# A change to a kernel

A Trainium2 kernel in raw Bass. Each change is traced through the code before it is run; then its result is given, and at the end why.

## The inputs

From the reference program:

~~~python
kernel_name = 'mk_perceiver_d2_seqx_r8_da69f1'
~~~

The reference program's inputs, by name, type and shape:

~~~text
x: float32 [2, 128, 128]
ctx_1024: float32 [2, 2048, 128]
mask_Bx1xSxS2_ff0: float32 [2, 1, 128, 2048]
L0_xattn_wq: float32 [128, 16, 8]
L0_xattn_wk: float32 [128, 16, 8]
L0_xattn_wv: float32 [128, 16, 8]
L0_xattn_wo: float32 [16, 8, 128]
L0_attn_W_dq: float32 [64, 128]
L0_attn_W_uq: float32 [128, 64]
L0_attn_W_dkv: float32 [64, 128]
L0_attn_W_uk: float32 [128, 64]
L0_attn_W_uv: float32 [128, 64]
L0_attn_W_o: float32 [128, 128]
L0_ffn_W: float32 [8, 128, 128]
L0_ffn_b: float32 [8, 128]
L0_ffn_logits: float32 [8]
L0_ffn_u: float32 [8]
L1_xattn_Wq: float32 [128, 128]
L1_xattn_Wk: float32 [128, 128]
L1_xattn_Wv: float32 [128, 128]
L1_xattn_Wo: float32 [128, 128]
L1_xattn_bo: float32 [128]
L1_attn_attn_w: float32 [384, 128]
L1_attn_attn_b: float32 [384]
L1_attn_out_w: float32 [128, 128]
L1_attn_out_b: float32 [128]
L1_ffn_router_weight: float32 [16, 128]
L1_ffn_e_bias: float32 [16]
L1_ffn_gate_w: float32 [16, 64, 128]
L1_ffn_up_w: float32 [16, 64, 128]
L1_ffn_down_w: float32 [16, 128, 64]
L1_ffn_sh_gate_w: float32 [128, 128]
L1_ffn_sh_up_w: float32 [128, 128]
L1_ffn_sh_down_w: float32 [128, 128]
~~~

## The kernel

This version passes the check below. Parts that the changes do not touch are left out, as marked.

~~~python
from contextlib import ExitStack
import numpy as np
import concourse.bass as bass
from concourse import mybir
F32 = mybir.dt.float32
BF16 = mybir.dt.bfloat16
U16 = mybir.dt.uint16
U32 = mybir.dt.uint32
I32 = mybir.dt.int32
ALU = mybir.AluOpType
ACT = mybir.ActivationFunctionType
AX = mybir.AxisListType
P = 128
B = 2
H = 16
HD = P // H
SK = 2048
NP = H // 2
NN = NP * B
# ... lines 20 to 27 left out
HOFF = 64
# ... lines 29 to 32 left out
NORMS = ("n0", "n1a", "n1b", "n2a", "n2b", "n3a", "n3b", "n4a", "n4b", "n5")
HALVES = dict(n1a=(0,), n1b=(1,), n2a=(0,), n2b=(1,), n3a=(0,), n3b=(1,), n4a=(0,), n4b=(1,))
# ... lines 35 to 44 left out
SCALE = float(HD) ** -0.5
# ... lines 46 to 52 left out
PK_B = dict(w_oT=0, w_uv=128, w_uk=192, wk1=256, wv1=384, wq1=512, wo1=640, aq=768, ak=896, av=1024,
            aoT=1152, router=1280, hsel=1296, qsel=1300, sel_o=1304, bq=1432, bk=1433,
# ... lines 55 to 61 left out
PK_M = dict(gate=0, up=1152, down=2304)
PK_M_W = 3456
K1_BANK = (0, 1, 2, 3)
S_BANK = ((0, 1, 2, 3), (4, 5, 6, 7))
# ... lines 66 to 72 stand in the diff
FOLDS = (0, 1, 2)
RING_BANK = (4, 5, 6)
def ring_slots():
    slots = {}
    for l in range(2):
        last = [(l, "q", 0)]
        for n in range(NN):
            for k in range(4):
                if k == 3 and n + 1 < NN:
                    last.append((l, "q", n + 1))
                last += [(l, "b", n, 2 * k), (l, "b", n, 2 * k + 1)]
                if k == 1 and n in FOLDS and l == 0:
# ... lines 85 to 91 stand in the diff
        first = len(slots)
        slots.update({key: (first + i, RING_BANK[i % 3]) for i, key in enumerate(last)})
    return slots
SLOT = ring_slots()
def perceiver_kernel(nc, packA, packB, packC, packR, packM, ffnW, ffnb, mask, ctxT, selq_d, selk_d, rep_d, cm_d, out):
    with ExitStack() as ctx:
# ... lines 98 to 100 left out
        def S(name):
            if name not in sems:
                sems[name] = ctx.enter_context(nc.semaphore(name))
            return sems[name]
# ... lines 105 to 122 left out
        q_rows = sb("q_rows", [P, NP, B * P], BF16)
# ... lines 124 to 130 left out
        o_all = sb("o_all", [P, NP, P])
        o_rec = sb("o_rec", [P, P])
        oT = sb("oT", [P, B * P])
        x = wA[:, 0:B * P].rearrange("p (b d) -> p b d", b=B)
        st = sb("st", [P, B, 6])
        mv = sb("mv", [P, B, 2])
        ve = sb("ve", [P, B])
        mhalf = sb("mhalf", [P, B])
        y0 = sb("y0", [P, B])
        yt = sb("yt", [P, B])
        rstd = sb("rstd", [P, B])
        xn = sb("xn", [P, B, P])
# ... lines 143 to 145 left out
        kexp = halves[:, :, 0:4 * P].rearrange("p b (j k) -> p b j k", j=4)
# ... lines 147 to 152 left out
        k_s = sb("k_s", [P, B, P])
        bq_s = sb("bq_s", [P, 1])
# ... lines 155 to 161 left out
        xo, ol_sb = att[:, 0, :], attT
# ... lines 163 to 168 left out
        gum = sb("gum", [1, 64])
        gidx = sb("gidx", [1, 8], U32)
        wsel = sb("wsel", [P, P])
        bsel = sb("bsel", [P, P])
        biases = sb("biases", [P, 3, P])
# ... lines 174 to 199 left out
        def B_(k, w=P):
            return wB[:, PK_B[k]:PK_B[k] + w]
# ... lines 202 to 207 left out
        sel_o = B_("sel_o", 128)
        WK = [A_("wk0"), B_("wk1")]
        WV = [A_("wv0"), B_("wv1")]
        WQ = [A_("wq0"), B_("wq1")]
        WO = [A_("wo0"), B_("wo1")]
        o_sums, l_sums = bank[:, 6, 2 * P:3 * P], bank[:, 6, 3 * P:4 * P]
        x_out = bank[:, 6, P:2 * P]
        def norms(ph):
            return NORMS.index(ph) + 1
        def turns(ph):
            return sum(p not in ("n1a", "n4a") for p in NORMS[:NORMS.index(ph) + 1])
        def rows_of(ph, b):
            return sum(len(HALVES.get(p, (0, 1))) for p in NORMS[:NORMS.index(ph)]) + HALVES.get(ph, (0, 1)).index(b) + 1
        def span(ph):
            bs = HALVES.get(ph, (0, 1))
            return slice(bs[0], bs[-1] + 1)
        def slot_no(*key):
            return SLOT[key][0] + 1
# ... lines 226 to 243 left out
        def _(sp):
# ... lines 245 to 254 left out
            def store_k(l, b, half):
                sp.wait_ge(S("k_low"), 8 * l + 4 * b + 2 * half + 2)
                t = half * SK // 2
                for kp in range(PARTS):
                    first = K_BASE[kp] // HD
                    dst = kscr[l, b, first:first + K_TIMES[kp], :, :, t:t + SK // 2].rearrange("s h d t -> (h d) s t")
                    src = kparts[:, kp, b * SK + t:b * SK + t + SK // 2].unsqueeze(1)
                    sp.dma_start(dst, src.to_broadcast([P, K_TIMES[kp], SK // 2])).then_inc(S(f"k_stored{b}"), 16)
# ... lines 263 to 265 left out
            def cross_k(l, n):
                if n % NP == (l == 0 and n < NP):
                    sp.wait_ge(S(f"k_stored{n // NP}"), 16 * STORES * (l + 1))
                if l or n >= U:
                    g = NN * l + n - U
                    sp.wait_ge(S("slot_full"), slot_no(g // NN, "b", g % NN, 7))
                load_k(l, n % NP, n // NP, n % U)
# ... lines 273 to 285 left out
            sp.dma_start(biases[:, :, :].rearrange("p k d -> p (k d)"),
                         packR[0:1, PK_R["bo1"]:PK_R["bo1"] + 3 * P].to_broadcast([P, 3 * P])).then_inc(S("in_bias"), 16)
            for n in range(8, NN):
# ... lines 289 to 292 left out
            sp.wait_ge(S("idx"), 1)
            idx = sp.value_load(gidx[0:1, 0:1], min_val=0, max_val=7)
            sp.dma_start(wsel[:, :], ffnW[bass.ds(idx, 1), :, :]).then_inc(S("in_sel"), 16)
            sp.dma_start(bsel[:, :], ffnb[bass.ds(idx, 1), :].to_broadcast([P, P])).then_inc(S("in_sel"), 16)
# ... lines 297 to 303 left out
            for n in range(8, NN):
# ... lines 305 to 309 left out
        def _(pool):
# ... lines 311 to 314 left out
            def norm(ph):
                r = span(ph)
                pool.wait_ge(S("norm_var"), norms(ph))
                pool.tensor_tensor(y0[:, r], ve[:, r], mhalf[:, r], ALU.pow).then_inc(S("norm_y0"), 1)
            def clear_v(b):
                pool.wait_ge(S("pv_done"), 4 * NP * (b + 1))
                pool.memset(v32[:, b, :, :], 0.0).then_inc(S("v32_zero"), 1)
                pool.wait_ge(S("v32_zero"), b + 1)
                pool.memset(v32[:, b, :, HD:HD + 1], 1.0).then_inc(S("v32_ones"), 1)
            def expand_q(l, b):
# ... lines 325 to 339 stand in the diff
                    .then_inc(S("v_biased"), 1)
            def prep_k(l, c):
                pool.wait_ge(S("k_mid"), 4 * l + c + 1)
                cols = slice(c * 512, (c + 1) * 512)
                pool.tensor_tensor(kparts[:, 2, cols], k_rest[c][:, :], kparts[:, 1, cols], ALU.subtract) \
                    .then_inc(S("k_low"), 1)
            def split_q():
                q = slice(P, 2 * P)
                pool.wait_ge(S("q_full"), 2)
                pool.tensor_tensor(q_rest[:, q], q_rest[:, q], q_parts[:, 0, q], ALU.subtract).then_inc(S("q_pool"), 1)
# ... lines 350 to 352 left out
                pool.tensor_tensor(q_parts[:, 2, q], q_rest[:, q], q_parts[:, 1, q], ALU.subtract) \
                    .then_inc(S("q_split2"), 1)
            def split_k(l, i):
                cols = slice((4 + i) * 512, (5 + i) * 512)
# ... lines 357 to 363 left out
                pool.tensor_tensor(k_rest[i][:, :], s_sb[:, i, :], kparts[:, 0, cols], ALU.subtract) \
# ... lines 365 to 368 left out
                pool.tensor_tensor(kparts[:, 2, cols], k_rest[i][:, :], kparts[:, 1, cols], ALU.subtract) \
                    .then_inc(S("k_low"), 1)
            def cross(l):
                g0 = NN * l
                for i in range(4 - K_LATE[l]):
                    split_k(l, i)
                for n in range(NN):
# ... lines 376 to 378 left out
                    if g >= 2:
                        pool.wait_ge(S("slot_full"), slot_no((g - 2) // NN, "q", (g - 2) % NN))
                    pool.tensor_copy(m3[:, :, HR], negm[n % 2][:, :]).then_inc(S("m_high"), 1)
                    pool.wait_ge(S("m_high"), g + 1)
                    pool.tensor_tensor(m3[:, :, HR + 1], negm[n % 2][:, :], m3[:, :, HR], ALU.subtract) \
                        .then_inc(S("m_rows"), 1)
                    if n < K_LATE[l]:
# ... lines 386 to 397 stand in the diff
            pool.tensor_copy(ident_b[:, :], ident).then_inc(S("idents"), 1)
            for c in range(4):
                prep_k(0, c)
            pool.wait_ge(S("m_zero"), 2)
            cross(0)
            for c in range(4):
                prep_k(1, c)
# ... lines 405 to 416 left out
            for f in range(2):
                pool.wait_ge(S("f_inner"), f + 1)
                pool.wait_ge(S("f_weight"), 1)
                pool.tensor_tensor(f_h[:, f, :], f_h[:, f, :], f_c[:, f, :], ALU.mult).then_inc(S("f_scaled"), 1)
        @block.scalar
        def _(act):
# ... lines 423 to 425 left out
            def link(ins):
                chain[0] += 1
                ins.then_inc(S("act_link"), 1)
                act.wait_ge(S("act_link"), chain[0])
            def copy(dst, src, scale=1.0):
                return act.activation(dst, src, ACT.Copy, scale=scale)
            def prep_k(l, c):
                act.wait_ge(S("k_proj"), 4 * l + c + 1)
                if l and c == 0:
                    act.wait_ge(S("k_stored0"), 16 * STORES)
                copy(kparts[:, 0, c * 512:(c + 1) * 512], bank[:, k_bank(l, c), :]).then_inc(S("k_high"), 1)
# ... lines 437 to 447 left out
            def half_q(l, b, src):
                if l:
                    act.wait_ge(S("bq_s"), 1)
                    return act.activation(q_s[:, b, :], src, ACT.Identity, bias=bq_s[:, :], scale=SCALE)
                return copy(q_s[:, b, :], src, SCALE)
            def half_k(l, b, src):
                if l:
                    return act.activation(k_s[:, b, :], src, ACT.Identity, bias=B_("bk", 1))
                return copy(k_s[:, b, :], src)
# ... lines 457 to 459 left out
            def query(l):
                act.wait_ge(S("q_proj"), l + 1)
                copy(q_parts[:, 0, :], bank[:, 1, 0:256], SCALE).then_inc(S("q_high"), 1)
# ... lines 463 to 466 left out
            def cross(l):
                g0 = NN * l
                def put_qe(n):
                    act.wait_ge(S("slot_full"), slot_no(l, "q", n))
                    copy(q_exp[n % 2][:, :], slot_bank(l, "q", n)[:, 0:P]).then_inc(S("slot_free"), 1)
                def take_o(first, end):
                    act.wait_ge(S("pv_done"), 4 * (g0 + end))
                    if first >= NP:
                        act.wait_ge(S("slot_full"), slot_no(l, "sums", 0))
                    elif l:
                        act.wait_ge(S("o_summed"), l)
                    a, w = first % NP, end - first
                    copy(o_all[:, a:a + w, :], bank[:, 7, first % 4 * P:(first % 4 + w) * P]
                         .rearrange("p (u q) -> p u q", q=P)).then_inc(S("o_taken"), 1)
                def take_sums():
                    act.wait_ge(S("slot_full"), slot_no(l, "sums", 0))
                    if l:
                        act.wait_ge(S("o_first"), l)
                    copy(ol_sb[:, :], slot_bank(l, "sums", 0)[:, 0:2 * P]).then_inc(S("slot_free"), 1)
                def exp_unit(n, j):
                    act.wait_ge(S("slot_full"), slot_no(l, "b", n, j))
                    if j % 2 == 0 and 4 * (g0 + n) + j // 2 >= 2:
                        act.wait_ge(S("pv_done"), 4 * (g0 + n) + j // 2 - 1)
                    act.activation(probs[:, j % 4, :], slot_bank(l, "b", n, j), ACT.Exp).then_inc(S("slot_free"), 1)
                def take_x(n):
                    act.wait_ge(S("slot_full"), slot_no(l, "x", n))
# ... lines 493 to 503 stand in the diff
                    last.then_inc(S("slot_free"), 1)
                def take_pieces(n):
                    act.wait_ge(S("slot_full"), slot_no(l, "piece", n))
                    copy(q_rows[:, n:n + 2, P:2 * P], slot_bank(l, "piece", n)[:, 0:2 * P]
                         .rearrange("p (i q) -> p i q", i=2)).then_inc(S("slot_free"), 1)
                def take_fold(n):
                    act.wait_ge(S("slot_full"), slot_no(l, "fold", n))
# ... lines 511 to 514 left out
                        last = copy(w_g[:, :], made[:, 2 * P:3 * P])
                    elif n == 1:
                        copy(k_effT[:, :], made[0:64, 0:P])
                        last = copy(wv_eff[:, :], made[:, P:2 * P])
# ... lines 519 to 525 stand in the diff
                        prep_v(0, 4 + i)
                else:
                    act.wait_ge(S("q_proj"), 3)
                    copy(q_parts[:, 0, P:2 * P], x_out, SCALE).then_inc(S("q_full"), 1)
                    copy(q_rest[:, P:2 * P], x_out, SCALE).then_inc(S("q_full"), 1)
# ... lines 531 to 533 left out
                for n in range(NN):
                    for j in range(8):
                        if j == 6 and n + 1 < NN:
                            put_qe(n + 1)
                        exp_unit(n, j)
                        if j == 1 and n in TAKES:
                            take_o(*TAKES[n])
                        if j == 3 and n in FOLDS and l == 0:
# ... lines 542 to 548 stand in the diff
                        if l == 0 and (n, j) in k1_after:
                            prep_k(1, k1_after[n, j])
                take_o(NN - 1, NN)
            def self_attention(l):
                def exp_fill(b):
                    act.wait_ge(S("s_neg"), 2 * l + b + 1)
                    act.activation(e_fill[:, b, :].rearrange("p (g j) -> p g j", g=4),
                                   s_max_of(b), ACT.Exp,
                                   bias=B_("fill", 1)).then_inc(S("e_fill"), 1)
# ... lines 558 to 567 left out
                half_k(l, 1, bank[:, 4, 0:P]).then_inc(S("k_s"), 1)
# ... lines 569 to 589 left out
            link(act.activation(gum[:, 0:8], R_("u", 8), ACT.Ln))
            act.activation(gum[:, 8:16], gum[:, 0:8], ACT.Ln, scale=-1.0).then_inc(S("gum_ln"), 1)
            act.wait_ge(S("gum_shift"), 1)
            act.activation(gum[:, 24:32], gum[:, 16:24], ACT.Exp).then_inc(S("gum_exp"), 1)
            act.wait_ge(S("gum_sum"), 1)
            act.activation(gum[:, 33:34], gum[:, 32:33], ACT.Ln).then_inc(S("gum_lse"), 1)
            act.wait_ge(S("gum_lse"), 1)
            act.activation(gum[:, 62:63], gum[:, 33:34], ACT.Exp, scale=-1.0)
            for c in range(3):
                prep_k(0, c)
            norm("n0")
            prep_k(0, 3)
# ... lines 602 to 635 left out
            copy(q_parts[:, 0, 0:P], bank[:, 1, 0:P], SCALE).then_inc(S("q_high"), 1)
# ... lines 637 to 659 left out
        def _(dve):
            chain = [0]
            def link(ins):
                chain[0] += 1
                ins.then_inc(S("dve_link"), 1)
                dve.wait_ge(S("dve_link"), chain[0])
# ... lines 666 to 674 left out
            def stats(b):
                link(V.bn_stats(st[:, b, :], x[:, b, :]))
                link(V.bn_aggr(mv[:, b, :], st[:, b, :]))
            def variance(ph):
                r = span(ph)
                V.tensor_scalar(ve[:, r], mv[:, r, 1], EPS, None, ALU.add).then_inc(S("norm_var"), 1)
            def rows(ph):
                bs, r = HALVES.get(ph, (0, 1)), span(ph)
                dve.wait_ge(S("norm_y0"), norms(ph))
                for b in bs:
                    last = V.scalar_tensor_tensor(yt[:, b:b + 1], y0[:, b:b + 1], ve[:, b:b + 1], y0[:, b:b + 1],
                                                  ALU.mult, ALU.mult)
                link(last)
                link(V.scalar_tensor_tensor(rstd[:, r], yt[:, r], -3.0, y0[:, r], ALU.add, ALU.mult))
                for b in bs:
                    V.tensor_scalar(xn[:, b, :], x[:, b, :], mv[:, b, 0:1], rstd[:, b:b + 1],
                                    ALU.subtract, ALU.mult).then_inc(S("norm_xn"), 1)
            def norm(ph, before=None):
                for b in range(B):
                    last = V.bn_stats(st[:, b, :], x[:, b, :])
                link(last)
                for b in range(B):
                    last = V.bn_aggr(mv[:, b, :], st[:, b, :])
                link(last)
                variance(ph)
                if before:
                    before()
                rows(ph)
# ... lines 703 to 723 stand in the diff
                dve.wait_ge(S("k_high"), k + 1)
                V.tensor_tensor(k_rest[c][:, :], bank[:, k_bank(l, c), :], kparts[:, 0, cols], ALU.subtract) \
                    .then_inc(S("k_rest1"), 1)
                if l or c < 2:
                    dve.wait_ge(S("k_rest1"), k + 1)
                    V.tensor_copy(kparts[:, 1, cols], k_rest[c][:, :]).then_inc(S("k_mid"), 1)
            def query(l):
                q = slice(0, P if l else 2 * P)
                dve.wait_ge(S("q_high"), l + 1)
                link(V.scalar_tensor_tensor(q_rest[:, q], bank[:, 1, q], SCALE, q_parts[:, 0, q],
                                            ALU.mult, ALU.subtract))
# ... lines 735 to 747 stand in the diff
                              bank[:, Q_BANK[k], :].rearrange("p (i q) -> p i q", i=2)).then_inc(S("q_rows2"), 1)
            def cross(l):
                g0 = NN * l
                def maxima(n, w):
                    dve.wait_ge(S("a_done"), 4 * (g0 + n) + w + 1)
                    V.tensor_reduce(mx[n % 2][:, w, :], bank[:, 2 * (w % 2):2 * (w % 2) + 2, :], AX.X, ALU.max) \
                        .then_inc(S("max_done"), 1)
                def negate(n):
                    dve.wait_ge(S("max_done"), 4 * (g0 + n + 1))
# ... lines 757 to 762 left out
                    V.tensor_copy(q_rows[:, 4:8, 0:P].rearrange("p (g i) q -> p g i q", g=2),
                                  bank[:, 4:6, 0:2 * P].rearrange("p g (i q) -> p g i q", i=2)).then_inc(S("q_rows2"), 1)
                for w in range(4):
                    maxima(0, w)
# ... lines 767 to 801 stand in the diff
                        dve.wait_ge(S("sa_done"), 2 * l + b + 1)
                    if l == 0 and b == 0 and i == 0:
                        dve.wait_ge(S("neg_zero"), 1)
                    last = V.tensor_reduce(s_max_of(b)[:, 2 * i:2 * i + 2, :],
                                           bank[:, S_BANK[b][2 * i]:S_BANK[b][2 * i] + 2, :].rearrange("p g (j k) -> p g j k", j=4),
                                           AX.X, ALU.max, negate=True)
                    if l and i:
                        link(last)
                        last = V.tensor_scalar(s_max_of(b), s_max_of(b), B_("nfill", 1), None, ALU.min)
                    if i:
                        last.then_inc(S("s_neg"), 1)
                def finish(b):
                    if l:
# ... lines 815 to 818 left out
                        link(V.tensor_tensor(o_fill[:, b, :, :], suf,
                                             e_fill[:, b, :].unsqueeze(2).to_broadcast([P, H, VW]), ALU.mult))
                    dve.wait_ge(S("o_back"), 2 * l + b + 1)
                    o = bank[:, BACK_BANK[b], :].rearrange("p (h w) -> p h w", w=VP)
                    if l:
                        link(V.tensor_tensor(o_fill[:, b, :, :], o_fill[:, b, :, :], o[:, :, 0:VW], ALU.add))
                        o = o_fill[:, b, :, :]
                    link(V.reciprocal(s_rec[:, b, :], o[:, :, HD]))
                    V.tensor_tensor(att[:, b, :].rearrange("p (h d) -> p h d", h=H), o[:, :, 0:HD],
                                    s_rec[:, b, :].unsqueeze(2).to_broadcast([P, H, HD]), ALU.mult) \
# ... lines 829 to 833 left out
                stats(1)
                variance(ph)
                rows(ph)
                s_max(0, 1)
                expand_k(l, 1)
# ... lines 839 to 842 left out
                if within:
                    dve.wait_ge(S("norm_xn"), rows_of(ph, 1))
# ... lines 845 to 849 left out
                if l == 0:
                    link(V.tensor_tensor(x[:, 0, :], att[:, 0, :], x[:, 0, :], ALU.add))
                    stats(0)
                    variance("n2a")
                finish(1)
                dve.wait_ge(S("att"), 2 * l + 2)
                if l == 0:
                    rows("n2a")
                    link(V.tensor_tensor(x[:, 1, :], att[:, 1, :], x[:, 1, :], ALU.add))
                    stats(1)
                    variance("n2b")
                else:
                    for b in range(B):
                        dve.wait_ge(S("att_out"), b + 1)
                        link(V.tensor_tensor(x[:, b, :], bank[:, PV_BANK[b], 0:P], x[:, b, :], ALU.add))
                        stats(b)
            dve.wait_ge(S("in_R"), 16)
            link(V.tensor_reduce(gum[:, 34:35], R_("logits", 8), AX.X, ALU.max))
            V.tensor_scalar(gum[:, 16:24], R_("logits", 8), gum[:, 34:35], None, ALU.subtract) \
                .then_inc(S("gum_shift"), 1)
            def gum_sum():
                dve.wait_ge(S("gum_exp"), 1)
                V.tensor_reduce(gum[:, 32:33], gum[:, 24:32], AX.X, ALU.add).then_inc(S("gum_sum"), 1)
            dve.wait_ge(S("in_A"), 16)
            norm("n0", gum_sum)
            for c in range(4):
                prep_k(0, c)
            query(0)
            dve.wait_ge(S("in_mask0"), 16)
            V.tensor_scalar(s_sb[:, 4:8, :].rearrange("p w n -> p (w n)"), mask_s[:, 0, :], 0.0, None, ALU.not_equal,
                            ALU.add, accum_out=flag_f[:, 0:1])
            dve.wait_ge(S("in_mask1"), 16)
            V.tensor_scalar(probs[:, 2:4, :].rearrange("p w n -> p (w n)"), mask_s[:, 1, 0:SK // 2], 0.0, None,
                            ALU.not_equal, ALU.add, accum_out=flag_f[:, 3:4])
# ... lines 884 to 890 left out
            def add_bias(bias, ready):
                ready()
                link(V.tensor_tensor(x[:, :, :], x[:, :, :], bias.unsqueeze(1).to_broadcast([P, B, P]), ALU.add))
            self_attention(0)
            def add_choice(ph, b):
                dve.wait_ge(S("norm_xn"), rows_of(ph, b))
                link(V.tensor_tensor(x[:, b, :], x[:, b, :], bsel[:, :], ALU.add))
            def add_ff(b):
                dve.wait_ge(S("ff_out"), b + 1)
                link(V.tensor_tensor(x[:, b, :], bank[:, (1, 4)[b], 0:P], x[:, b, :], ALU.add))
                stats(b)
                variance(("n3a", "n3b")[b])
# ... lines 903 to 905 left out
            rows("n2b")
            add_choice("n2b", 1)
            rows("n3a")
            add_ff(1)
            query(1)
            rows("n3b")
            dve.wait_ge(S("norm_xn"), rows_of("n3b", 1))
            cross(1)
            self_attention(1, lambda: add_bias(biases[:, 2, :], lambda: None))
            variance("n5")
            rows("n5")
            dve.wait_ge(S("r_exp"), 1)
            link(V.tensor_scalar(r_e[:, :, :], r_e[:, :, :], 1.0, None, ALU.add))
            link(V.reciprocal(r_sc[:, :, :], r_e[:, :, :]))
            V.tensor_tensor(r_scb[:, :, :], r_sc[:, :, :],
                            bank[:, 1, 64:64 + E].unsqueeze(1).to_broadcast([P, B, E]), ALU.add).then_inc(S("r_biased"), 1)
            dve.wait_ge(S("r_biased"), 1)
            g4 = r_scb[:, :, :].rearrange("p b (g k) -> p (b g) k", k=4)
            V.tensor_tensor(r_six[:, :, 0:3], g4[:, :, 0:3], g4[:, :, 1:4], ALU.add)
            V.tensor_tensor(r_six[:, :, 3:5], g4[:, :, 0:2], g4[:, :, 2:4], ALU.add)
            link(V.tensor_tensor(r_six[:, :, 5:6], g4[:, :, 0:1], g4[:, :, 3:4], ALU.add))
# ... lines 927 to 949 left out
            link(V.tensor_scalar(r_sum[:, :], r_sum[:, :], 1e-20, None, ALU.add))
            link(V.reciprocal(r_sum[:, :], r_sum[:, :]))
            link(V.scalar_tensor_tensor(comb[:, :, :], r_sum[:, :].unsqueeze(2).to_broadcast([P, B, E]), ROUTED_SCALE,
                                        r_mr2[:, :, :], ALU.mult, ALU.mult))
            link(V.tensor_copy(comb_parts[:, :, 0, :], comb[:, :, :]))
            link(V.tensor_tensor(comb_rest[:, :, :], comb[:, :, :], comb_parts[:, :, 0, :], ALU.subtract))
            link(V.tensor_copy(comb_parts[:, :, 1, :], comb_rest[:, :, :]))
            V.tensor_tensor(comb_parts[:, :, 2, :], comb_rest[:, :, :], comb_parts[:, :, 1, :], ALU.subtract) \
                .then_inc(S("comb"), 1)
            for f in range(FB1):
                dve.wait_ge(S("f_silu"), f + 1)
                V.tensor_tensor(f_h[:, f, :], f_t[:, f, :], bank[:, f_bank(f), 256:512], ALU.mult) \
                    .then_inc(S("f_inner"), 1)
            for f in range(2, FB):
                dve.wait_ge(S("f_inner"), f + 1)
                dve.wait_ge(S("rep_done"), f // 2 + 1)
                V.tensor_tensor(f_h[:, f, :], f_h[:, f, :],
                                bank[:, r_bank(f // 2), f % 2 * 256:(f % 2 + 1) * 256], ALU.mult).then_inc(S("f_scaled2"), 1)
            for b in range(B):
                dve.wait_ge(S("down_done"), 1)
                V.tensor_tensor(x[:, b, :], bank[:, b, 0:P], x[:, b, :], ALU.add).then_inc(S("y_ready"), 1)
        @block.tensor
        def _(pe):
# ... lines 973 to 978 left out
            def prep_k(l, c):
                if l == 0:
                    pe.wait_ge(S(f"in_ctx{c // 2}"), 16)
                mm(bank[:, k_bank(l, c), :], WK[l], ctxT_s[:, c * 512:(c + 1) * 512]).then_inc(S("k_proj"), 1)
# ... lines 983 to 988 left out
            def early_k(l, i):
# ... lines 990 to 993 left out
                elif i >= 2:
# ... lines 995 to 1005 left out
            def transpose_xn(ph):
                keep_clock(*KEEP_NORM[ph])
                for b in range(B):
                    pe.wait_ge(S("norm_xn"), rows_of(ph, b))
                    last = T.transpose(bank[:, 0, b * P:(b + 1) * P], xn[:, b, :], ident)
# ... lines 1011 to 1014 left out
            def group(g):
                return slice(32 * g, 32 * g + 32)
            def mask(b, t, groups):
                for c in range(4):
                    for g in groups:
                        mm(bank[group(c), S_BANK[b][g], :].rearrange("p (j k) -> p j k", j=4),
                           ident_b[group(g), group(g)], cm[group(g), t, c, :].unsqueeze(1).to_broadcast([32, 4, P]),
                           stop=False)
            def weights_self(l):
                return (B_("aq"), B_("ak"), B_("av")) if l else (w_g[:, :], wk_eff[:, :], wv_eff[:, :])
# ... lines 1025 to 1029 left out
            def half_turn(ph, out_):
                b = HALVES[ph][0]
                pe.wait_ge(S("norm_xn"), rows_of(ph, b))
                T.transpose(out_, xn[:, b, :], ident).then_inc(S("norm_xnTp"), 1)
# ... lines 1034 to 1036 left out
            def half_place():
                for i in range(2):
                    for s in range(PARTS):
                        for g in range(4):
                            r = slice(32 * g, 32 * g + 32)
# ... lines 1042 to 1045 left out
            def place_pieces(p):
                pe.wait_ge(S("slot_free"), slot_no(1, "piece", p) - 3)
                if p == 0:
                    pe.wait_ge(S("q_split2"), 1)
                r = slice(p // 2 * 32, p // 2 * 32 + 32)
# ... lines 1051 to 1056 left out
            def place_q():
                for i in range(2):
                    for s in range(PARTS):
                        for g in range(4):
                            r = slice(32 * g, 32 * g + 32)
# ... lines 1062 to 1065 left out
            def cross(l, masked):
                g0 = NN * l
                def slot_ready(*key):
                    if slot_no(*key) > slot_no(l, "q", 0) + 2:
                        pe.wait_ge(S("slot_free"), slot_no(*key) - 3)
                def make_x(n):
                    wq, wk, wv = weights_self(l)
                    out_ = slot_bank(l, "x", n)[:, 0:P]
                    slot_ready(l, "x", n)
# ... lines 1075 to 1087 stand in the diff
                    last.then_inc(S("slot_full"), 1)
                def fold(n):
                    out_ = slot_bank(0, "fold", n)
                    slot_ready(0, "fold", n)
                    if n == 0:
                        pe.wait_ge(S("in_C"), 32)
                        mm(out_[0:64, 0:P], B_("w_uv", 64), B_("w_oT"))
                        mm(out_[:, P:2 * P], C_("w_uqT"), C_("w_dq"))
                        last = mm(out_[:, 2 * P:3 * P], C_("w_dq"), C_("w_uqT"))
                    elif n == 1:
                        pe.wait_ge(S("slot_free"), slot_no(0, "fold", 0))
                        mm(out_[0:64, 0:P], B_("w_uk", 64), w_gT[:, :])
                        last = mm(out_[:, P:2 * P], C_("w_dkv"), v_eff[:, :])
                    else:
                        pe.wait_ge(S("slot_free"), slot_no(0, "fold", 1))
                        last = mm(out_[:, 0:P], C_("w_dkv"), k_effT[:, :])
                    last.then_inc(S("slot_full"), 1)
                def put_exp(n):
# ... lines 1106 to 1109 left out
                    mm(out_, ident_b[:, :], q_rows[:, n % NP, (n // NP) * P:(n // NP + 1) * P], start=False) \
                        .then_inc(S("slot_full"), 1)
                def a_ready(n, w):
                    if g0 + n == 0:
                        pe.wait_ge(S("k_first"), w + 1)
                    elif w == 0:
                        pe.wait_ge(S(f"k_loaded{n % U}"), K_LOADS * 16 * ((g0 + n) // U + (n % U > 0)))
                    if 4 * (g0 + n) + w >= 2:
                        pe.wait_ge(S("max_done"), 4 * (g0 + n) + w - 1)
                def a_head(n, w, a):
                    rows, keys = slice(a * HOFF, (a + 1) * HOFF), slice(w * 512, (w + 1) * 512)
                    o = bank[:, 2 * (w % 2) + a, :]
                    last = mm(o, q_rows[rows, n % NP, (n // NP) * P:(n // NP + 1) * P], kpair[n % U][rows, keys],
                              stop=not masked)
                    if masked:
                        last = mm(o, ident, mask_s[:, n // NP, keys], start=False)
                    return last
                def b_unit(n, j):
                    k, a = j // 2, j % 2
                    rows = slice(a * HOFF, (a + 1) * HOFF)
                    if j == 0:
                        pe.wait_ge(S("slot_free"), slot_no(l, "q", n))
# ... lines 1132 to 1134 left out
                    for t in range(4):
                        c = 4 * k + t
                        o = slot_bank(l, "b", n, j)[:, t * P:(t + 1) * P]
                        last = mm(o, kpair[n % U][rows, c * P:(c + 1) * P], q_exp[n % 2][rows, :], stop=not masked)
                        if masked:
                            last = mm(o, mask_s[:, n // NP, c * P:(c + 1) * P], ident, start=False)
                    last.then_inc(S("slot_full"), 1)
                def pv_group(n, k):
                    if k == 0 and g0 + n and (n == 0 or n in TAKES):
                        pe.wait_ge(S("o_taken"), takes(l, n))
                    pe.wait_ge(S("slot_free"), slot_no(l, "b", n, 2 * k + 1))
                    for t in range(4):
                        for a in range(2):
                            row = (2 * a + t % 2) * 32
                            last = mm(bank[row:row + VW, 7, n % 4 * P:(n % 4 + 1) * P], v_all[l][:, n // NP, 4 * k + t, n % NP * 2 + a, :],
# ... lines 1150 to 1152 left out
                def sums(b):
                    out_ = bank[:, 6, 2 * P:4 * P] if b else slot_bank(l, "sums", 0)[:, 0:2 * P]
                    if b == 0:
                        slot_ready(l, "sums", 0)
                    if l == 0:
                        pe.wait_ge(S("in_B"), 16)
                    pe.wait_ge(S("o_taken"), N_TAKES * (l + 1) if b else takes(l, NP))
                    for i in range(2):
                        for half in range(2):
                            c = (2 * i + half) * 32
                            for g in range(4):
                                last = mm(out_[group(g), i * P:(i + 1) * P], sel_o[:, c:c + 32], o_all[:, 4 * half + g, :],
                                          start=(half == 0), stop=(half == 1))
                    last.then_inc(S("o_summed" if b else "slot_full"), 1)
                def ahead(n, k):
                    if n == 0:
                        return [[(1, 2)], [(1, 3)], [(2, 0)], [(2, 1), (2, 2)]][k]
# ... lines 1170 to 1176 stand in the diff
                        pe.wait_ge(S("k_staged"), 7)
                    a_ready(n, w)
                    a_head(n, w, 0)
                    a_head(n, w, 1).then_inc(S("a_done"), 1)
# ... lines 1181 to 1188 left out
                    elif l == 0 and i == 1:
                        pe.wait_ge(S("q_rows2"), 2)
                        prep_v(0, 4)
                    elif l == 0 and i == 2:
                        early_k(0, 1)
                    elif l == 0 and i == 3:
                        prep_v(0, 5)
                        early_k(0, 2)
                    elif l == 0 and i == 4:
                        prep_v(0, 6)
                        early_k(0, 3)
                    elif l == 0 and i == 5:
# ... lines 1201 to 1211 left out
                for n in range(NN):
                    for k in range(4):
                        if k == 3 and n + 1 < NN:
# ... lines 1215 to 1218 left out
                            a_head(an, aw, 1)
                            a_head(an, aw, 0).then_inc(S("a_done"), 1)
                        b_unit(n, 2 * k + 1)
                        if k == 1 and n in FOLDS and l == 0:
# ... lines 1223 to 1235 stand in the diff
                        elif n:
                            pv_group(n - 1, 3)
                pv_group(NN - 1, 3)
                pe.wait_ge(S("max_done"), g0 * 4 + 4 * NN)
# ... lines 1240 to 1243 left out
                sums(1)
            def self_attention(l):
                wq, wk, wv = weights_self(l)
                ph = ("n1b", "n4b")[l]
                def scores(b):
                    if b:
                        pe.wait_ge(S("q_s"), l + 1)
                    pe.wait_ge(S("kexp"), 2 * l + b + 1)
                    for g in range(4):
                        last = mm(bank[:, S_BANK[b][g], :], q_s[group(g), b, :],
                                  kexp[group(g), b, :, :].rearrange("p j k -> p (j k)"), start=False)
# ... lines 1255 to 1266 left out
                def turned(b, groups):
                    if b:
                        pe.wait_ge(S("k_s"), l + 1)
                    pe.wait_ge(S("qexp"), 2 * l + b + 1)
                    for g in groups:
                        mm(bank[:, S_BANK[b][g], :], k_s[group(g), b, :],
                           qexp[group(g), b, :, :].rearrange("p j q -> p (j q)"), start=False, stop=False)
                def subtract(b):
# ... lines 1275 to 1278 left out
                def values(b, g):
                    if g == 0:
                        if l:
                            pe.wait_ge(S("v_biased"), b + 1)
                        elif b:
# ... lines 1284 to 1296 left out
                pe.wait_ge(S("o_div"), l + 1)
                mm(bank[:, 5, 0:P], oT[:, P:2 * P], WO[l]).then_inc(S("o_out"), 1)
# ... lines 1299 to 1303 left out
                pe.wait_ge(S("norm_xn"), rows_of(ph, 1))
                T.transpose(bank[:, 4, P:2 * P], xn[:, 1, :], ident).then_inc(S("norm_xnTp"), 1)
# ... lines 1306 to 1311 left out
                pe.wait_ge(S("k_s"), l + 1)
# ... lines 1313 to 1322 left out
                subtract(0)
# ... lines 1324 to 1328 left out
                subtract(1)
# ... lines 1330 to 1332 left out
                if l:
                    pe.wait_ge(S("v_biased"), 2)
                    w = H * VW
                    for b in range(B):
                        last = mm(bank[:, SUF_BANK, b * w:(b + 1) * w].rearrange("p (h c) -> p h c", c=VW),
                                  B_("upper"), v32[:, b, :, 0:VW])
# ... lines 1339 to 1344 left out
                else:
                    keep_clock(7, 4)
                    for b in range(B):
# ... lines 1348 to 1351 left out
                        mm(bank[:, PV_BANK[b], 0:P], attT[:, b * P:(b + 1) * P], B_("aoT")).then_inc(S("att_out"), 1)
# ... lines 1353 to 1356 left out
            for c in range(3):
                prep_k(0, c)
# ... lines 1359 to 1467 left out
def constants():
# ... lines 1469 to 1487 left out
    hsel = np.zeros((P, 4), np.float32)
# ... lines 1489 to 1503 left out
def by_tile(w):
    rows = [16 * (g + 4 * half) + i for g in range(4) for half in range(2) for i in range(16)]
    return w[rows]
def kernel(**inp):
# ... lines 1508 to 1510 left out
    cm, fill, upper, selq, selk, kone, sel_o, hsel, qsel, rep = constants()
# ... lines 1512 to 1518 left out
    bq, bk, bv = (ab[:, i].reshape(P) for i in range(3))
# ... lines 1520 to 1543 left out
~~~

## The check

Each version is built for the chip and then run in the instruction-level simulator with its race detector on. The run must end, and the outputs must be finite and agree with the reference within bounds. A version can fail by a data race, a semaphore race, a deadlock, NaN or inf, wrong values, a read of memory that it has not written, or a refusal by the build. The simulator fills memory that was never written with NaN and refuses most reads of bytes that still belong to an earlier tile.

## Change 1, to the kernel above

~~~diff
--- before.py
+++ after.py
@@ -66,7 +66,7 @@
 PV_BANK = (0, 4)
 BACK_BANK = (1, 5)
 SUF_BANK = 2
-X_UNIT = (9, 11, 12, 13, 14)
+X_UNIT = (9, 12, 13, 14, 15)
 TAKES = {4: (0, 4), 8: (4, 8), 12: (8, 12), 15: (12, 15)}
 N_TAKES = len(TAKES) + 1
 PIECES = (0, 2, 4, 6)
@@ -85,7 +85,7 @@
                     last.append((l, "fold", n))
                 if k == 1 and n in PIECES and l == 1:
                     last.append((l, "piece", n))
-                if k == 1 and n == NP:
+                if k == 2 and n == NP:
                     last.append((l, "sums", 0))
                 if k == 1 and n in X_UNIT:
                     last.append((l, "x", n))
@@ -325,15 +325,20 @@
                 if b:
                     pool.wait_ge(S("q_s"), l + 1)
                 else:
-                    pool.wait_ge(S("slot_free"), slot_no(l, "x", 12))
+                    pool.wait_ge(S("slot_free"), slot_no(l, "x", 13))
                 pool.tensor_tensor(qexp[:, b, :, :], q_s[:, b, :].unsqueeze(1).to_broadcast([P, 4, P]),
                                    B_("hsel", 4).unsqueeze(2).to_broadcast([P, 4, P]), ALU.mult) \
                     .then_inc(S("qexp"), 1)
+            def expand_first_k(l):
+                pool.wait_ge(S("slot_free"), slot_no(l, "x", 14))
+                pool.tensor_tensor(kexp[:, 0, :, :], k_s[:, 0, :].unsqueeze(1).to_broadcast([P, 4, P]),
+                                   B_("hsel", 4).unsqueeze(2).to_broadcast([P, 4, P]), ALU.mult) \
+                    .then_inc(S("kexp"), 1)
             def bias_v(b):
                 if b:
                     pool.wait_ge(S("v32"), 2)
                 else:
-                    pool.wait_ge(S("slot_free"), slot_no(1, "x", 14))
+                    pool.wait_ge(S("slot_free"), slot_no(1, "x", 15))
                 pool.wait_ge(S("in_bias"), 16)
                 v = v32[:, b, :, 0:HD]
                 pool.tensor_tensor(v, v, biases[:, 1, :].rearrange("p (h d) -> p h d", h=H), ALU.add) \
@@ -386,12 +391,17 @@
                         split_k(l, 4 - K_LATE[l] + n)
                     if l == 0 and n == 5:
                         pool.memset(s_neg[:, :, :], 0.0).then_inc(S("neg_zero"), 1)
-                    if l == 0 and n == 9:
+                    if n == 9:
+                        pool.wait_ge(S("o_rec"), 2 * l + 1)
+                        pool.tensor_tensor(oT[:, 0:P], ol_sb[:, 0:P], o_rec[:, :], ALU.mult).then_inc(S("o_first"), 1)
+                    if l == 0 and n == 10:
                         clear_v(0)
-                    if n == 10:
+                    if n == 11:
                         norm(("n1a", "n4a")[l])
                     if n == 14:
                         expand_q(l, 0)
+                    if n == 15:
+                        expand_first_k(l)
             pool.wait_ge(S("mhalf"), 1)
             norm("n0")
             pool.wait_ge(S("in_A"), 16)
@@ -493,11 +503,11 @@
                     src = slot_bank(l, "x", n)[:, 0:P]
                     if n == 9:
                         last = copy(xo[:, :], src)
-                    elif n == 11:
+                    elif n == 12:
                         last = copy(xnT[:, 0:P], src, -0.5)
-                    elif n == 12:
+                    elif n == 13:
                         last = half_q(l, 0, src)
-                    elif n == 13:
+                    elif n == 14:
                         last = half_k(l, 0, src)
                     else:
                         last = half_v(l, 0, src)
@@ -519,7 +529,7 @@
                     else:
                         last = copy(wk_eff[:, :], made[:, 0:P])
                     last.then_inc(S("slot_free"), 1)
-                k1_after = {(14, 7): 0, (15, 2): 1, (15, 4): 2, (15, 6): 3}
+                k1_after = {(14, 6): 0, (15, 0): 1, (15, 2): 2, (15, 4): 3}
                 if l == 0:
                     for i in range(4):
                         stage_k(0, i)
@@ -542,7 +552,7 @@
                             take_fold(n)
                         if j == 3 and n in PIECES and l == 1:
                             take_pieces(n)
-                        if j == 3 and n == NP:
+                        if j == 5 and n == NP:
                             take_sums()
                         if j == 3 and n in X_UNIT:
                             take_x(n)
@@ -703,21 +713,15 @@
             def add_out(l, b, src):
                 link(V.tensor_tensor(x[:, b, :], src, x[:, b, :], ALU.add))
             def expand_k(l, b):
-                if b:
-                    dve.wait_ge(S("k_s"), l + 1)
-                else:
-                    dve.wait_ge(S("slot_free"), slot_no(l, "x", 13))
+                dve.wait_ge(S("k_s"), l + 1)
                 V.tensor_tensor(kexp[:, b, :, :], k_s[:, b, :].unsqueeze(1).to_broadcast([P, 4, P]),
                                 B_("hsel", 4).unsqueeze(2).to_broadcast([P, 4, P]), ALU.mult).then_inc(S("kexp"), 1)
-            def divide(l, b):
-                if b:
-                    dve.wait_ge(S("o_summed"), l + 1)
-                else:
-                    dve.wait_ge(S("slot_free"), slot_no(l, "sums", 0))
-                V.reciprocal(o_rec[:, :], l_sums if b else ol_sb[:, P:2 * P]).then_inc(S("o_rec"), 1)
-                dve.wait_ge(S("o_rec"), B * l + b + 1)
-                V.tensor_tensor(oT[:, b * P:(b + 1) * P], o_sums if b else ol_sb[:, 0:P], o_rec[:, :], ALU.mult) \
-                    .then_inc(S("o_div" if b else "o_first"), 1)
+            def divide(l):
+                dve.wait_ge(S("o_summed"), l + 1)
+                dve.wait_ge(S("o_first"), l + 1)
+                V.reciprocal(o_rec[:, :], l_sums).then_inc(S("o_rec"), 1)
+                dve.wait_ge(S("o_rec"), 2 * l + 2)
+                V.tensor_tensor(oT[:, P:2 * P], o_sums, o_rec[:, :], ALU.mult).then_inc(S("o_div"), 1)
             def prep_k(l, c):
                 k = 4 * l + c
                 cols = slice(c * 512, (c + 1) * 512)
@@ -735,13 +739,21 @@
                 link(V.tensor_copy(q_parts[:, 1, q], q_rest[:, q]))
                 V.tensor_tensor(q_parts[:, 2, q], q_rest[:, q], q_parts[:, 1, q], ALU.subtract) \
                     .then_inc(S("q_split"), 1)
-            def choose():
-                dve.wait_ge(S("gum_lse"), 1)
-                link(V.tensor_scalar(gum[:, 36:44], gum[:, 16:24], gum[:, 33:34], None, ALU.subtract))
-                dve.wait_ge(S("gum_ln"), 1)
-                link(V.tensor_tensor(gum[:, 44:52], gum[:, 36:44], gum[:, 8:16], ALU.subtract))
-                link(V.max(gum[:, 52:60], gum[:, 44:52]))
-                V.max_index(gidx[:, :], gum[:, 52:60], gum[:, 44:52]).then_inc(S("idx"), 1)
+            def choose(step):
+                if step == 0:
+                    dve.wait_ge(S("gum_lse"), 1)
+                    V.tensor_scalar(gum[:, 36:44], gum[:, 16:24], gum[:, 33:34], None, ALU.subtract) \
+                        .then_inc(S("choice"), 1)
+                elif step == 1:
+                    dve.wait_ge(S("gum_ln"), 1)
+                    dve.wait_ge(S("choice"), 1)
+                    V.tensor_tensor(gum[:, 44:52], gum[:, 36:44], gum[:, 8:16], ALU.subtract).then_inc(S("choice"), 1)
+                elif step == 2:
+                    dve.wait_ge(S("choice"), 2)
+                    V.max(gum[:, 52:60], gum[:, 44:52]).then_inc(S("choice"), 1)
+                else:
+                    dve.wait_ge(S("choice"), 3)
+                    V.max_index(gidx[:, :], gum[:, 52:60], gum[:, 44:52]).then_inc(S("idx"), 1)
             def put_rows(l, k):
                 dve.wait_ge(S("q_placed"), l + 1)
                 V.tensor_copy(q_rows[:, 2 * k:2 * k + 2, :],
@@ -767,35 +779,60 @@
                 negate(0)
                 for w in range(3):
                     maxima(1, w)
+                steps = 6 * l
+                xr = slice(0, 1)
+                def between(n, w):
+                    if l == 0 and n == 2:
+                        choose(w)
+                    elif l == 0 and (n, w) == (3, 0):
+                        choose(3)
+                    elif l and (n, w) == (4, 0):
+                        dve.wait_ge(S("in_bias"), 16)
+                        V.tensor_tensor(x[:, :, :], x[:, :, :],
+                                        biases[:, 0, :].unsqueeze(1).to_broadcast([P, B, P]), ALU.add).then_inc(S("x_step"), 1)
+                    elif l and (n, w) == (4, 1):
+                        V.tensor_scalar(bq_s[:, :], B_("bq", 1), SCALE, None, ALU.mult).then_inc(S("bq_s"), 1)
+                    elif (n, w) == (NP, 2):
+                        dve.wait_ge(S("slot_free"), slot_no(l, "sums", 0))
+                        V.reciprocal(o_rec[:, :], ol_sb[:, P:2 * P]).then_inc(S("o_rec"), 1)
+                    elif (n, w) == (9, 2):
+                        dve.wait_ge(S("slot_free"), slot_no(l, "x", n))
+                        if l:
+                            dve.wait_ge(S("x_step"), steps)
+                        V.tensor_tensor(x[:, 0, :], xo[:, :], x[:, 0, :], ALU.add).then_inc(S("x_step"), 1)
+                    elif (n, w) == (10, 0):
+                        dve.wait_ge(S("x_step"), steps + 1)
+                        V.bn_stats(st[:, 0, :], x[:, 0, :]).then_inc(S("x_step"), 1)
+                    elif (n, w) == (10, 1):
+                        dve.wait_ge(S("x_step"), steps + 2)
+                        V.bn_aggr(mv[:, 0, :], st[:, 0, :]).then_inc(S("x_step"), 1)
+                    elif (n, w) == (10, 2):
+                        dve.wait_ge(S("x_step"), steps + 3)
+                        variance(("n1a", "n4a")[l])
+                    elif (n, w) == (11, 0):
+                        dve.wait_ge(S("norm_y0"), norms(("n1a", "n4a")[l]))
+                        V.scalar_tensor_tensor(yt[:, xr], y0[:, xr], ve[:, xr], y0[:, xr], ALU.mult, ALU.mult) \
+                            .then_inc(S("x_step"), 1)
+                    elif (n, w) == (11, 1):
+                        dve.wait_ge(S("x_step"), steps + 4)
+                        V.scalar_tensor_tensor(rstd[:, xr], yt[:, xr], -3.0, y0[:, xr], ALU.add, ALU.mult) \
+                            .then_inc(S("x_step"), 1)
+                    elif (n, w) == (11, 2):
+                        dve.wait_ge(S("x_step"), steps + 5)
+                        V.tensor_scalar(xn[:, 0, :], x[:, 0, :], mv[:, 0, 0:1], rstd[:, 0:1],
+                                        ALU.subtract, ALU.mult).then_inc(S("norm_xn"), 1)
                 for n in range(NN):
                     if n + 1 < NN:
                         maxima(n + 1, 3)
                         negate(n + 1)
-                    elif l == 0:
-                        prep_k(1, 1)
-                        prep_k(1, 2)
-                    if l == 0 and n == 2:
-                        choose()
-                    if l and n == 4:
-                        add_bias(biases[:, 0, :], lambda: dve.wait_ge(S("in_bias"), 16))
-                        V.tensor_scalar(bq_s[:, :], B_("bq", 1), SCALE, None, ALU.mult).then_inc(S("bq_s"), 1)
-                    if n == 8:
-                        divide(l, 0)
-                    elif n == 9:
-                        dve.wait_ge(S("slot_free"), slot_no(l, "x", n))
-                        link(V.tensor_tensor(x[:, 0, :], xo[:, :], x[:, 0, :], ALU.add))
-                        stats(0)
-                        variance(("n1a", "n4a")[l])
-                    elif n == 10:
-                        rows(("n1a", "n4a")[l])
-                    elif n == 13:
-                        expand_k(l, 0)
-                    if n + 2 < NN:
-                        for w in range(3):
+                    if l == 0 and n + 2 >= NN:
+                        prep_k(1, 2 * (n + 2 - NN))
+                        prep_k(1, 2 * (n + 2 - NN) + 1)
+                    for w in range(3):
+                        if n + 2 < NN:
                             maxima(n + 2, w)
-                    elif l == 0:
-                        prep_k(1, 0 if n + 1 < NN else 3)
-                divide(l, 1)
+                        between(n, w)
+                divide(l)
             def self_attention(l, within=None):
                 def s_max(b, i):
                     if i == 0:
@@ -1075,13 +1112,13 @@
                     if n == 9:
                         pe.wait_ge(S("o_first"), l + 1)
                         last = mm(out_, oT[:, 0:P], WO[l])
-                    elif n == 11:
+                    elif n == 12:
                         pe.wait_ge(S("norm_xn"), rows_of(("n1a", "n4a")[l], 0))
                         last = T.transpose(out_, xn[:, 0, :], ident)
-                    elif n == 12:
-                        pe.wait_ge(S("slot_free"), slot_no(l, "x", 11))
+                    elif n == 13:
+                        pe.wait_ge(S("slot_free"), slot_no(l, "x", 12))
                         last = mm(out_, wq, xnT[:, 0:P])
-                    elif n == 13:
+                    elif n == 14:
                         last = mm(out_, wk, xnT[:, 0:P])
                     else:
                         last = mm(out_, xnT[:, 0:P], wv)
@@ -1170,7 +1207,7 @@
                     if k == 0:
                         return [(n + 1, 3)] if n + 1 < NN else []
                     return [(n + 2, k - 1)] if n + 2 < NN else []
-                k1_at = {(14, 3): 0, (15, 0): 1, (15, 1): 2, (15, 2): 3}
+                k1_at = {(14, 2): 0, (14, 3): 1, (15, 0): 2, (15, 1): 3}
                 pe.wait_ge(S("q_rows"), 2 + l)
                 for i, (n, w) in enumerate([(0, 0), (0, 1), (0, 2), (0, 3), (1, 0), (1, 1)]):
                     if l and i == 1:
@@ -1223,13 +1260,12 @@
                             fold(n)
                         if k == 1 and n in PIECES and l == 1:
                             place_pieces(n)
-                        if k == 1 and n == NP:
-                            sums(0)
+                            if k == 2 and n == NP:
+                                sums(0)
                         if k == 1 and n in X_UNIT:
                             make_x(n)
                         if l == 0 and (n, k) in k1_at:
-                            if n + 1 < NN:
-                                pe.wait_ge(S("max_done"), 4 * NN)
+                            pe.wait_ge(S("max_done"), 4 * NN - (k1_at[n, k] < 2))
                             prep_k(1, k1_at[n, k])
                         if k:
                             pv_group(n, k - 1)
~~~

### Trace

1. The hunks in diff order.
 - `X_UNIT` becomes (9, 12, 13, 14, 15): ring keys "x".
 - `ring_slots`: the "sums" key moves from k == 1 to k == 2 of n == NP (NP = 8). `SLOT`, semaphores `slot_full`/`slot_free`, ring banks 4, 5, 6.
 - Pool helpers: `expand_q` and `bias_v` wait for x 13 and x 15; new `expand_first_k` writes `kexp[:, 0]`, increments `kexp`.
 - Pool `cross`: at n == 9 writes `oT[:, 0:P]` and increments `o_first`; `clear_v(0)` moves to 10, the norm to 11, `expand_first_k` to 15.
 - ACT `take_x`: renumbered to 12, 13, 14.
 - ACT `k1_after`: earlier keys.
 - ACT `take_sums` moves from j == 3 to j == 5.
 - DVE: `expand_k` waits `k_s` only; `divide(l)` handles half 1 only.
 - DVE `choose(step)`: split over semaphore `choice`.
 - DVE `cross`: new `between`, semaphores `x_step`, `o_rec`; `prep_k(1, ...)` moved.
 - PE `make_x`: renumbered.
 - PE `k1_at`: earlier keys.
 - PE loop: `sums(0)` and the `max_done` wait altered.

2. X units. `ring_slots` appends "x" at k == 1 for n in `X_UNIT`; PE calls `make_x(n)` at `k == 1 and n in X_UNIT`; ACT calls `take_x(n)` at j == 3, after `exp_unit(n, 3)`. All three place x after b(n,3). The chain 12 (transpose into `xnT`), 13 (`wq`), 14 (`wk`), 15 (`wv`) agrees on both engines. `make_x(13)` waits `slot_no(l, "x", 12)`, and later units follow it on PE. The renumbering closes.

3. Sums placement in the ring. For n = 8 the list is now b(8,0), b(8,1), b(8,2), b(8,3), b(8,4), b(8,5), sums, q(9), b(8,6), b(8,7). Call the number of sums S; then b(8,3) = S-3, b(8,4) = S-2, b(8,5) = S-1, q(9) = S+1, b(8,6) = S+2, b(8,7) = S+3. ACT runs `exp_unit(8, 5)`, then `take_sums()`, then at j == 6 `put_qe(9)`. ACT matches the ring. The producer on PE has to supply the fill.

4. The PE loop as indented after the change reads: `if k == 1 and n in PIECES and l == 1:`, then at one level deeper `place_pieces(n)`, and at that same deeper level `if k == 2 and n == NP:` with `sums(0)` inside. Does the inner condition ever hold? It is reached only when k == 1, n in (0, 2, 4, 6) and l == 1. There k == 2 is false, and n == 8 is not in PIECES either. So `sums(0)` is never emitted, in either cross pass. The old lines stood at the outer level; the only other printed call, `sums(1)` after the loop, writes bank 6 columns 2P to 4P and increments `o_summed`, because its last line is `S("o_summed" if b else "slot_full")`.

5. What follows at n = 8, l = 0? After b(8,5), `slot_full` is S-1. ACT `take_sums` waits for `slot_no(l, "sums", 0)`, that is S. PE goes on to `put_exp(9)`, whose increment raises `slot_full` to S. It is free to run: a ring slot of number S+1 needs `slot_free` at S-2, and exp of b(8,4) gives that. So ACT is let through by the wrong fill, and copies columns 0:2P of the ring bank that S shares with S-3, still holding scores of b(8,3). That data was written on all 128 rows, so it is not unwritten memory. PE next writes that bank at S+3, with a wait for `slot_free` S, so nothing collides in this read either.

6. Does the lag block at once? `put_qe(9)` waits S+1, and b(8,6) raises the count to S+1. `exp_unit(8, 6)` waits S+2, and b(8,7) raises it to S+2; b(8,7) itself needs `slot_free` S, which `take_sums` gave. In general ACT reads slot m once PE has filled m+1, and filling m+1 needs `slot_free` m-2. With three banks there is room for this. b(9,0) waits for q(9) freed, which came with b(8,6). `pv_group(n, k-1)` runs after b(n, 2k+1), so its wait for b(n, 2k-1) has later fills behind it. Steps 5 and 6 therefore give wrong data but no stop at n = 8.

7. The end of the first pass. The last ring key of l = 0 is b(15,7); call its number N. Each key of l = 0 except sums is filled once, so `slot_full` stops at N-1 after PE's `b_unit(15, 7)`. ACT `exp_unit(15, 7)` executes `act.wait_ge(S("slot_full"), slot_no(l, "b", n, j))`, a wait for N. PE after the loop calls `pv_group(NN - 1, 3)`, which starts with `pe.wait_ge(S("slot_free"), slot_no(l, "b", n, 2 * k + 1))`, a wait for N on `slot_free`. That increment comes only from ACT's exp of b(15,7). ACT waits for PE and PE waits for ACT. The next ring fills, of l = 1, stand later in PE's program, beyond this wait. Nothing printed supplies a further `slot_full` increment. The two engines block forever.

8. Can any of the wrong data end the run earlier? The DVE takes `V.reciprocal(o_rec[:, :], ol_sb[:, P:2 * P])` on stale scores. Those are finite differences; an exact zero would give an infinity, which is possible but not forced. The product enters `oT[:, 0:P]`, `x` and the norm. Wrong values in the output cannot be compared because the run does not reach the output.

9. The remaining places.
 - `x_step` in l = 0: increments at (9,2), (10,0), (10,1), (11,0), (11,1) make 5, and l = 1 adds one at (4,0), making 6 = `steps`. The waits steps+1 to steps+5 match.
 - `o_rec`: increments 1 and 2 in l = 0, then 3 and 4; Pool waits 2l+1, `divide` waits 2l+2. `divide` also waits `o_first`, so Pool has read `o_rec` before it is overwritten.
 - `choice` counts 1, 2, 3 on one engine, each waited for.
 - `k1_at`: `max_done` 63 for c = 0, 1 covers maxima(15,2), the last reader of banks 0 and 1; 64 covers banks 2 and 3.
 - `kexp` is now incremented by Pool for half 0 and by the DVE for half 1, both counted by `kexp`. Whether PE's use of half 0 orders them rests on left-out lines of `self_attention`, which come after the stop in step 7.
 - Operands of Pool's new instructions (`ol_sb`, `o_rec`, `oT`, `k_s`, `kexp`) come from SBUF allocations or views as printed, in keeping with the Trainium skill's PSUM page, which bars GpSimd from PSUM. `ol_sb` is filled by ACT's copy ordered through `slot_free` and `o_rec`.

10. Weighing. The fault met on every schedule is the unreachable `sums(0)`: `slot_full` ends one short of `slot_no(0, "b", 15, 7)`, and PE and ACT stop on each other at the end of `cross(0)`. The stale read at n = 8 comes earlier in time but breaks no ordering and shows only as values. An infinity from the reciprocal of a zero score is a minor alternative. The forecast is a deadlock.

Verdict before the run: it deadlocks (chance of passing: 2 in 100).

### Result

The version produced NaN or inf.

~~~text
NonfiniteError: o_rec has 1 nonfinite elements, 0.006103515625%
~~~

## Trying a fix

Step 4 names the fault: `sums(0)` is unreachable. The message is its value effect, raised before the deadlock of step 7: the reciprocal of an unsummed `ol_sb` leaves 1 nonfinite element among the 128 × 128 = 16384 of `o_rec`, which is 0.006103515625%.

~~~diff
--- before.py
+++ after.py
@@ -1261,6 +1261,6 @@
                         if k == 1 and n in PIECES and l == 1:
                             place_pieces(n)
-                            if k == 2 and n == NP:
-                                sums(0)
+                        if k == 2 and n == NP:
+                            sums(0)
                         if k == 1 and n in X_UNIT:
                             make_x(n)
~~~

At the outer level `sums(0)` runs after b(8,5) and before q(9), its place in `ring_slots`, so `ol_sb` gets real sums and the fill count reaches b(15,7). Its wait for `o_taken` is met by `take_o` at j == 1. The main remaining risk is `kexp`, now incremented by Pool and the DVE: left-out lines of `self_attention` decide whether that is a semaphore race. The moved waits show no cycle, so passing is likely. Chance of passing: 82 in 100.

The patched version passed the check.

The pass confirms that issuing `sums(0)` at the outer level cures the fault, with the ring order of the change kept and nothing given up. The forecast's doubt about `kexp` brought no race in this run. That `takes(l, NP)` is met by `take_o` at j == 1 rests partly on a left-out definition. The patched version was not run on a chip.

## Why change 1 failed

The deciding rule comes from the code: `slot_full` is a count, and a counted slot carries no identity, so any later fill can satisfy a wait meant for a missing one. Before the change, `if k == 1 and n == NP:` stood at the outer level, so the entry in `SLOT` had its fill. A chip would be harmed too, since it would divide by the same wrong data (not run).

The trace in hindsight. Step 4 found the cause, and step 5 followed the stale scores into `ol_sb`. Step 8 stopped short: it called an infinity "possible but not forced" and went no further into what the scores are.

The printed code pointed to it: `act.activation(probs[:, j % 4, :], slot_bank(l, "b", n, j), ACT.Exp)` has no bias, and `m3` is built from `negm`, so the maximum is likely already taken off inside the scores. Zero is then a natural value at a maximum, although whether one element lands exactly on it depends on the inputs.

Step 10 went wrong. It said that the stale read "shows only as values", called the infinity "a minor alternative", and ranked the later hang above it. The reciprocal runs at (NP, 2), n = 8, long before the wait at b(15,7), so it was met first. The words "no stop at n = 8" in step 6 hold for the waits alone: the check ended the run on the nonfinite element that the reciprocal left in `o_rec`. The hang of step 7 was not reached in the failing run; its arithmetic is not contradicted, and the patched version lacks it because `sums(0)` is issued there.

To carry over. When a producer is dropped from a counted ring, follow the stale data through each consumer, above all into a reciprocal, before settling on the deadlock that the missing count causes later.
